# A change to a kernel

A Trainium2 kernel in raw Bass. Each change is traced through the code before it is run; then its result is given, and at the end why.

## The inputs

From the reference program:

~~~python
kernel_name = 'mk_seq_preln_d1_jaxref_r4_c6da50'
_drawn_inputs = setup_inputs
def setup_inputs(seed: int=0):
    np.random.seed(seed)
    _w = jnp.asarray
    def _L0_attn_setup():
        import jax, jax.numpy as jnp
        import numpy as np
        B, T, D = (4, 1024, 256)
        HD = 64
        H = D // HD
        C = 64
        key = jax.random.key(seed)
        k1, k2, k3 = jax.random.split(key, 3)
        out = jax.random.normal(k1, (B, T, D), jnp.float32)
        W_write = jax.random.normal(k2, (D, D), jnp.float32) * 0.03
        W_read = jax.random.normal(k3, (D, D), jnp.float32) * 0.03
        decay = jnp.full((H,), 4.6, jnp.float32)
        log_alpha = jnp.log(jnp.full((H,), 0.03, jnp.float32))
        return {'out': out, 'W_write': W_write, 'W_read': W_read, 'decay': decay, 'log_alpha': log_alpha}
    _L0_attn_in = _L0_attn_setup()
    def _L0_ffn_setup():
        import jax, jax.numpy as jnp
        import numpy as np
        NUM_EXPERTS = 8
        TOP_K = 2
        key = jax.random.key(seed)
        ks = jax.random.split(key, 6)
        B, S, D, F = (2, 512, 256, 1024)
        E = NUM_EXPERTS
        sd = 1.0 / np.sqrt(D)
        sf = 1.0 / np.sqrt(F)
        return {'x': jax.random.normal(ks[0], (B, S, D), dtype=jnp.float32), 'gate_w': jax.random.normal(ks[1], (E, D), dtype=jnp.float32) * sd, 'w1': jax.random.uniform(ks[2], (F, E, D), dtype=jnp.float32, minval=-sd, maxval=sd), 'b1': jax.random.uniform(ks[3], (E, F), dtype=jnp.float32, minval=-sd, maxval=sd), 'w2': jax.random.uniform(ks[4], (D, E, F), dtype=jnp.float32, minval=-sf, maxval=sf), 'b2': jax.random.uniform(ks[5], (E, D), dtype=jnp.float32, minval=-sf, maxval=sf)}
    _L0_ffn_in = _L0_ffn_setup()
    _d = {'L0_attn_out': _L0_attn_in['out'], 'L0_attn_W_write': _L0_attn_in['W_write'], 'L0_attn_W_read': _L0_attn_in['W_read'], 'L0_attn_decay': _L0_attn_in['decay'], 'L0_attn_log_alpha': _L0_attn_in['log_alpha'], 'L0_ffn_gate_w': _L0_ffn_in['gate_w'], 'L0_ffn_w1': _L0_ffn_in['w1'], 'L0_ffn_b1': _L0_ffn_in['b1'], 'L0_ffn_w2': _L0_ffn_in['w2'], 'L0_ffn_b2': _L0_ffn_in['b2']}
    _x0 = _d['L0_attn_out']
    _d['L0_attn_out'] = jax.random.normal(jax.random.fold_in(jax.random.key(seed), 1), (2, 2048, 256), dtype=_x0.dtype)
    del _x0
    return _d
def setup_inputs(seed=0):
    import zlib
    import numpy as np
    out = dict(_drawn_inputs(seed))
    spreads = {'L0_attn_decay': (4.599999904632568, 0.2), 'L0_attn_log_alpha': (-3.5065579414367676, 0.2)}
    factors = {'L0_ffn_b1': 8.0, 'L0_ffn_b2': 8.0}
    for name, (base, spread) in spreads.items():
        noise = np.random.default_rng([zlib.crc32(name.encode()), seed]).standard_normal(out[name].shape)
        drawn = base * np.exp(spread * noise) if base else spread * noise
        out[name] = jnp.asarray(drawn.astype(out[name].dtype))
    for name, factor in factors.items():
        out[name] = (out[name] * factor).astype(out[name].dtype)
    return out
~~~

## The kernel

This version passes the check below. Parts that the changes do not touch are left out, as marked.

~~~python
from contextlib import ExitStack
import numpy as np
import concourse.bass as bass
from concourse import mybir
F32 = mybir.dt.float32
F16 = mybir.dt.float16
BF16 = mybir.dt.bfloat16
I32 = mybir.dt.int32
U32 = mybir.dt.uint32
ALU = mybir.AluOpType
ACT = mybir.ActivationFunctionType
AX = mybir.AxisListType
P = 128
B, T, D = 2, 2048, 256
H, HD = 4, 64
E, F = 8, 1024
KD = D // P
# ... lines 18 to 29 left out
ROW = D + E + 1
# ... lines 31 to 56 left out
CONST = {}
# ... lines 58 to 61 left out
    CONST[_name] = (_at, _width)
    _at += _width
NCONST = _at
# ... lines 65 to 88 left out
def build(nc, x, w_write, w_read, decay, log_alpha, gate_w, experts, b1, b2, const, out):
    with ExitStack() as ctx:
        def sb(name, shape, dt=F32):
            return ctx.enter_context(nc.sbuf_tensor(name, shape, dt))
        def sem(name):
            return ctx.enter_context(nc.semaphore(name))
        sent = nc.dram_tensor("sent_rows", (E * CAP, ROW), F32, kind="Internal").ap()
        x_rows = x.rearrange("b t d -> (b t) d")
        weights = sb("weights", [P, (NPIECE + AHEAD) * PIECE])
        halves = weights[:].bitcast(F16)
        consts = sb("consts", [P, NCONST])
        def const_of(name, rows=P):
            a, w = CONST[name]
            return consts[0:rows, a:a + w]
        ident = const_of("ident")
        before = const_of("before")
        before16 = sb("before16", [P, P], BF16)
        ones16 = sb("ones16", [P, P], BF16)
        ww16 = sb("ww16", [P, 2, KD * D], F16)
        wwT16 = ww16[:].rearrange("p h (k d) -> p h k d", k=KD)
        wrT = sb("wrT", [P, KD, D])
        gateT = sb("gateT", [P, KD, E])
        gam = sb("gam", [P, H])
        lng = sb("lng", [P, H + KD])
        alphas = sb("alphas", [P, H + KD])
        decayM = sb("decayM", [P, 2, KD, P])
        decayQ = sb("decayQ", [P, KD, P])
        decayK = sb("decayK", [P, H])
        decayC = sb("decayC", [P, KD])
# ... lines 118 to 121 left out
        base = sb("base", [P, E])
        token_i = sb("token_i", [P, 2 * NCH], I32)
        pad = sb("pad", [P, 2, ROW])
        padrow_i = sb("padrow_i", [P, 2], I32)
# ... lines 126 to 129 left out
        zrow = compare[:, 0:2 * D]
        tab_i = sb("tab_i", [P, 2 * NT], I32)
# ... lines 132 to 146 left out
        xt = carve(2 * 2 * D).rearrange("p (s b d) -> p s b d", s=2, b=2)
        xn = carve(2 * 2 * D).rearrange("p (s b d) -> p s b d", s=2, b=2)
        xnT = carve(2 * 2 * KD * (P + 1)).bitcast(F16).rearrange("p (h s b k t) -> p h s b k t", h=2, s=2, b=2, k=KD)
        keys = carve(2 * 2 * D).rearrange("p (s b d) -> p s b d", s=2, b=2)
        queries = carve(2 * 2 * D).rearrange("p (s b k t) -> p s b k t", s=2, b=2, k=KD)
        vals = carve(2 * D).rearrange("p (b d) -> p b d", b=2)
        scores = carve(2 * H * P).rearrange("p (b s k t) -> p b s k t", b=2, s=2, k=KD)
        state = carve(B * KD * HD).rearrange("p (b k i) -> p b k i", b=2, k=KD)
        end_early = at[0]
        res = carve(4 * 2 * D)
        readsT = carve(2 * 2 * KD * (P + 1)).rearrange("p (s b k t) -> p s b k t", s=2, b=2, k=KD)
        xmT = carve(2 * D).rearrange("p (b k t) -> p b k t", b=2, k=KD)
# ... lines 159 to 164 stand in the diff
        turned = carve(2 * 2 * KD * TILE // 2).bitcast(F16).rearrange("p (s h k t) -> p s h k t", s=2, h=2, k=KD)
        b2_cur = carve(2 * D).rearrange("p (s d) -> p s d", s=2)
        act = carve(2 * 2 * TILE).rearrange("p (s w) -> p s w", s=2)
        h_hi = carve(4 * TILE).bitcast(F16).rearrange("p (s w) -> p s w", s=4)
        h_lo = carve(4 * TILE).bitcast(F16).rearrange("p (s w) -> p s w", s=4)
        yout = carve(4 * D).rearrange("p (s d) -> p s d", s=4)
# ... lines 171 to 180 left out
        stats1 = by_batch(small(B * 6))
        moments1 = by_batch(small(B * 2))
        rs1, shift1, gain1 = ([small(B) for _ in range(2)] for _ in range(3))
# ... lines 184 to 193 left out
        slot_i = small(ROWS * B * 2, I32).rearrange("p (s w) -> p s w", s=ROWS)
# ... lines 195 to 220 left out
        const_in = sem("const_in")
        decay_in = sem("decay_in")
        proj_in = sem("proj_in")
        read_in = sem("read_in")
        gate_in = sem("gate_in")
        setup_act = sem("setup_act")
# ... lines 227 to 232 stand in the diff
        zrow_out = sem("zrow_out")
        S = {n: sem(n) for n in (
            "stats1_done", "moments1_done", "ve1_done", "rs1_done", "shift1_done", "gain1_done", "xn_done", "xT_ps", "xT_done", "xcol_done", "xlo_done",
            "res_done", "keys_done", "queries_done", "val_ps", "val_done", "score_ps", "score_done",
# ... lines 237 to 241 left out
        early_done = sem("early_done")
        wide_done = sem("wide_done")
        half_done = sem("half_done")
        table_step = sem("table_step")
        pad_out = sem("pad_out")
        padrow_done = sem("padrow_done")
        pad_sent = sem("pad_sent")
        b2_in = [sem(f"b2_in{s}") for s in range(2)]
        tile_ld = [sem(f"tile_ld{s}") for s in range(4)]
        rows_ld = [sem(f"rows_ld{s}") for s in range(2)]
        S2 = {n: sem(n) for n in ("gate_done", "turned_done", "thi_done", "tlo_done", "prep_done", "h_ps", "act_done", "hhi_done", "hhi_act_done", "split_done", "l2_done", "ylow_done", "ybias_done",
                                  "yout_done", "last_ps")}
        added = sem("added")
        block = ctx.enter_context(nc.Block())
        def active(n, lag):
            return 0 <= n - lag < NCH
        def reached(eng, name, n):
            if n >= 0:
                eng.wait_ge(S[name], n + 1)
        def loaded(eng, slot_sem, n, par):
            if n >= 0:
                eng.wait_ge(slot_sem, (n - par) * 8 + 16)
# ... lines 264 to 273 left out
        def res_of(n):
            a = (n % 4) * (B * D)
            return res[:, a:a + B * D].rearrange("p (b d) -> p b d", b=B)
        def both(rows, n):
            return rows[0:B * T, :].rearrange("(b t) d -> t b d", b=B)[n * P:(n + 1) * P]
# ... lines 279 to 298 left out
        def _(sp):
            def load_x(n, par):
                reached(sp, "res_done", n - 2)
                reached(sp, "xn_done", n - 2)
                sp.dma_start(xt[:, par], both(x_rows, n)).then_inc(x_in[par], 16)
# ... lines 304 to 309 stand in the diff
            sp.dma_start(b1T[:], b1).then_inc(gate_in, 16)
            def load_piece(j):
                reached(sp, "wlo_done", j - 4)
                o = (j + AHEAD) * PIECE
# ... lines 314 to 320 stand in the diff
                        load_piece(j)
                if n == 3:
                    sp.wait_ge(setup_pool, 3)
                    sp.dma_start(out[TOK:TOK + TILE, :].rearrange("(p c) d -> p (c d)", c=2),
                                 zrow).then_inc(zrow_out, 16)
                if n == NCH + 1:
                    sp.wait_ge(early_done, 1)
                    for m in range(NCH - LAG - ROWS, NCH - LAG):
                        scattered(sp, m)
                    for name in ("res_done", "xT_ps"):
                        reached(sp, name, NCH - 1)
                    reached(sp, "keys_done", NCH - 2)
                    load_rows(0)
                    load_rows(1)
                if active(n, 3):
                    m = n - 3
                    reached(sp, "x1_done", m)
                    if active(n, 1):
                        reached(sp, "res_done", m + 2)
                    sp.dma_start(both(out, m), res_of(m)).then_inc(x1_out[1 - par], 16)
                if n >= PACED:
                    for j, passed in zip(splits(n + 1), ("score_ps", "read_ps", "read_ps")):
                        reached(sp, passed, n - 2)
                        load_piece(j)
            def load_rows(i):
                came(sp, "turned_done", i - 2)
                n = rows_of(i)
                r = sp.value_load(tile_row_i[0:1, i:i + 1], min_val=0, max_val=E * CAP - n)
                for q in range(NQ):
                    sp.dma_start(tile_rows[q * SQ:(q + 1) * SQ, i % 2, 0:n * KD].rearrange("j (g c) -> j g c", c=KD * SQ),
                                 sent[bass.ds(r, n), q * KD * SQ:(q + 1) * KD * SQ].rearrange("(g j) c -> j g c", j=SQ)
                                 ).then_inc(rows_ld[i % 2], 16)
                added_unit(sp, UNIT[i + 1] - 9)
                for c, u in enumerate(units(i)):
                    sp.dma_start(tile_in[:, u % 8], sent[bass.ds(r + c * P, P), D:ROW]).then_inc(tile_ld[i % 4], 16)
            def load_bias(i):
                came(sp, "ybias_done", UNIT[max(i - 1, 0)] - 1)
                e = sp.value_load(tile_exp_i[0:1, i:i + 1], min_val=0, max_val=E - 1)
                sp.dma_start(b2_cur[:, i % 2], b2[bass.ds(e, 1), :].to_broadcast([P, D])).then_inc(b2_in[i % 2], 16)
            stage_one(step, 0)
            step(NCH + 2)
            for name in ("val_ps", "score_ps"):
                reached(sp, name, NCH - 1)
            load_bias(0)
            for i in range(2, NT):
                if i == NE:
                    for e in range(E - 1):
                        sp.dma_start(sent[e * CAP:e * CAP + TILE, :].rearrange("(p c) w -> p (c w)", c=2),
                                     pad[:].rearrange("p c w -> p (c w)")).then_inc(pad_out, 16)
                    sp.wait_ge(wide_done, 1)
                    for m in range(NCH - ROWS, NCH):
                        scattered(sp, m)
                    sp.wait_ge(pad_out, 16 * (E - 1))
                    sp.wait_ge(pad_sent, 32)
                if i == NE + 1:
                    sp.wait_ge(half_done, 1)
# ... lines 377 to 380 left out
        def _(pool):
            pool.memset(minus_half[:], -0.5).then_inc(setup_pool, 1)
            pool.memset(zcol[:], 0.0)
            pool.memset(state[:], 0.0)
            last = pool.memset(readsT[:, 0, :, :, 0:1], 0.0)
            last.then_inc(setup_pool, 1)
# ... lines 387 to 394 stand in the diff
                        (3, moments2, ve2, rs2, shift2, "moments2_done", "ve2_done", "rs2_done", "shift2_done",
                         "xm_done", 0)):
                    if active(n, lag):
# ... lines 398 to 400 left out
                        pool.tensor_scalar(ve, moments[:, :, 1], EPS, None, ALU.add)
                        pool.tensor_scalar(shift, moments[:, :, 0], -1.0, None, ALU.mult).then_inc(S[mid], 1)
# ... lines 403 to 405 left out
                        pool.tensor_tensor(shift, shift, rs, ALU.mult).then_inc(S[last], 1)
                if active(n, 5):
# ... lines 408 to 410 left out
                    for b in range(B):
                        for k in range(2):
                            at_bk = slot_i[:, m % ROWS, 2 * b + k:2 * b + k + 1]
                            pool.indirect_dma_start(
# ... lines 415 to 422 stand in the diff
                            out=sent, out_offset=bass.IndirectOffsetOnAxis(ap=padrow_i[:, c:c + 1], axis=0),
                            in_=pad[:, c, :], in_offset=None).then_inc(pad_sent, 16)
            stage_one(step, 0)
            def add(i):
# ... lines 427 to 434 left out
                for u in units(i):
                    came(pool, "ybias_done", u)
                    at_u = tile_in[:, u % 8, E:E + 1].bitcast(I32)
# ... lines 438 to 448 left out
        def _(a):
            for src, dst in ((decay, gam), (log_alpha, alphas)):
                a.dma_start(dst[:, 0:H], src.rearrange("(a h) -> a h", a=1).to_broadcast([P, H])).then_inc(decay_in, 16)
            a.wait_ge(decay_in, 32)
            a.activation(gam[:], gam[:], ACT.Exp, scale=-1.0).then_inc(setup_act, 1)
            a.wait_ge(setup_dve, 3)
            a.activation(lng[:, 0:H], gam[:], ACT.Ln).then_inc(setup_act, 1)
# ... lines 456 to 466 stand in the diff
                                        bias=alphas[:, h:h + 1])
                last.then_inc(setup_act, 1)
            def split_high(j):
                a.wait_ge(w_in[j % 4], 16 * (j // 4 + 1))
                reached(a, "wlo_done", j - AHEAD)
                a.activation(halves[:, j * 2 * PIECE:j * 2 * PIECE + PIECE], weights[:, (j + AHEAD) * PIECE:(j + AHEAD + 1) * PIECE],
                             ACT.Copy, scale=WSCALE).then_inc(S["whi_done"], 1)
# ... lines 474 to 485 left out
            def exponential(m):
                reached(a, "shifted_done", m)
                a.activation(shifted, shifted, ACT.Exp).then_inc(S["exp_done"], 1)
            def late_exponential():
                reached(a, "shifted_done", NCH - 1)
                a.activation(late_shifted[:], late_shifted[:], ACT.Exp).then_inc(S["exp_done"], 2)
            def ready_gelu():
                a.activation(warm[:], zcol[:, 0], ACT.Gelu_apprx_tanh)
# ... lines 494 to 500 stand in the diff
                                        bias=shift2[:, b:b + 1])
                last.then_inc(S["xm_done"], 1)
            def chunk_keys(m):
                s = m % 2
                reached(a, "xn_done", m)
                reached(a, "state_ps", m - 2)
                for h in range(H):
                    d = slice(h * HD, (h + 1) * HD)
                    last = a.activation(keys[:, s, :, d], xn[:, s, :, d], ACT.Copy,
                                        scale=decayK[:, h:h + 1])
                last.then_inc(S["keys_done"], 1)
            def chunk_values(m):
# ... lines 513 to 515 left out
                a.activation(vals, ps_val, ACT.Copy, scale=1.0 / WSCALE).then_inc(S["val_done"], 1)
            def chunk_normalise(m):
                s = m % 2
                reached(a, "shift1_done", m)
# ... lines 520 to 526 stand in the diff
            def reads_high(m):
                s = m % 2
                reached(a, "read_ps", m)
# ... lines 530 to 542 left out
            def last_column(m):
# ... lines 544 to 547 left out
                for k in range(KD):
                    src = zcol[:, 0:B] if m == NCH else ps_xT_of(m)[:, :, k, 0:1]
                    a.activation(queries[:, s, :, k, P - 1:P], src, ACT.Copy, scale=decayQ[:, k, P - 1:P])
                src = zcol[:] if m == NCH else ps_xT_of(m)[:, :, :, 0:1].rearrange("p b k t -> p (b k) t")
                a.activation(xnT[:, 0, s, :, :, P:P + 1].rearrange("p b k t -> p (b k) t"), src,
                             ACT.Copy).then_inc(S["xcol_done"], 1)
            def chunk_residual(m):
                s = m % 2
# ... lines 556 to 562 stand in the diff
                if 1 < n <= NCH + 1:
                    last_column(n - 1)
                if active(n, 1):
# ... lines 566 to 568 left out
                if active(n, 1):
                    chunk_residual(n - 1)
                if active(n, 5):
                    exponential(n - 5)
                if 1 <= n < NCH:
                    chunk_keys(n - 1)
                for j in splits(n)[1:2] if len(splits(n)) > 2 else ():
                    split_high(j)
                if active(n, 2):
                    chunk_values(n - 2)
                if active(n, 4):
# ... lines 580 to 582 left out
                if active(n, 0):
# ... lines 584 to 586 left out
                if active(n, 3):
                    normalise(n - 3)
                if n == NCH + 1:
# ... lines 590 to 606 stand in the diff
                came(a, "h_ps", g)
                if g == GROUP[i]:
                    came(a, "prep_done", i)
# ... lines 610 to 615 left out
                for m in range(per):
                    mm = per * (g - GROUP[i]) + m
                    last = a.activation(act[:, g % 2, m * n:(m + 1) * n], ps_h[:, g % 2, m * n:(m + 1) * n],
                                        ACT.Gelu_apprx_tanh, scale=1.0 / WSCALE, bias=b1_cur[:, i % 2, mm:mm + 1])
                last.then_inc(S2["act_done"], 1)
            def gated_bias(i):
# ... lines 622 to 624 left out
                for u in units(i):
                    a.activation(yout[:, u % 4], b2_cur[:, i % 2], ACT.Copy,
                                 scale=gate_cur[:, u % 8:u % 8 + 1]).then_inc(S2["yout_done"], 1)
# ... lines 628 to 656 left out
        def _(v):
            v.memset(ones16[:], 1.0).then_inc(setup_dve, 1)
            def split_low(j):
                reached(v, "whi_done", j)
                v.scalar_tensor_tensor(out=halves[:, j * 2 * PIECE + PIECE:(j + 1) * 2 * PIECE],
                                       in0=weights[:, (j + AHEAD) * PIECE:(j + AHEAD + 1) * PIECE], scalar=WSCALE,
                                       in1=halves[:, j * 2 * PIECE:j * 2 * PIECE + PIECE], op0=ALU.mult,
                                       op1=ALU.subtract).then_inc(S["wlo_done"], 1)
            def moments(n):
                reached(v, "stats1_done", n)
                reached(v, "ve1_done", n - 1)
                for b in range(B):
                    last = v.bn_aggr(moments1[:, b], stats1[:, b])
                last.then_inc(S["moments1_done"], 1)
# ... lines 671 to 681 left out
            def choose(m):
                reached(v, "top_at_done", m)
                v.tensor_tensor(pick[:], const_of("experts").unsqueeze(1).unsqueeze(1).to_broadcast([P, B, 2, E]),
# ... lines 685 to 689 left out
            def weigh_gates(m):
# ... lines 691 to 693 left out
                v.tensor_tensor(masked, shifted, mask[:], ALU.mult).then_inc(S["masked_done"], 1)
            def late_place(m):
                reached(v, "rank_ps", m)
                reached(v, "base_done", m - 1)
                v.tensor_tensor(slots, ps_rank, base[:].unsqueeze(1).to_broadcast([P, B, E]),
                                ALU.add).then_inc(S["slots_done"], 1)
                scattered(v, m - ROWS)
                v.tensor_copy(row[:, m % ROWS, :, ROW - 1].bitcast(I32),
                              token_i[:, 2 * m:2 * m + 2]).then_inc(S["token_done"], 1)
                reached(v, "slots_done", m)
                v.tensor_tensor(base[:], ps_total, base[:], ALU.add).then_inc(S["base_done"], 1)
                v.tensor_tensor(picked[:], pick[:], slots.unsqueeze(2).to_broadcast([P, B, 2, E]),
                                ALU.mult).then_inc(S["picked_done"], 1)
# ... lines 707 to 710 left out
            def late_gates():
# ... lines 712 to 716 left out
                v.tensor_tensor(late_masked[:], by_chunk, late_mask[:], ALU.mult).then_inc(S["masked_done"], 2)
# ... lines 718 to 721 left out
                for m in (LATE, NCH - 1):
                    scattered(v, m - ROWS)
                    c = m - LATE
                    v.tensor_tensor(row[:, m % ROWS, :, D:D + E], late_masked[:, c],
                                    late_rsum[:, c * B:(c + 1) * B].unsqueeze(2).to_broadcast([P, B, E]),
                                    ALU.mult).then_inc(S["gates_done"], 1)
# ... lines 728 to 733 stand in the diff
                v.reciprocal(rsum, esum).then_inc(S["rsum_done"], 1)
                reached(v, "slots_done", m)
                v.tensor_tensor(base[:], ps_total, base[:], ALU.add).then_inc(S["base_done"], 1)
                v.tensor_tensor(picked[:], pick[:], slots.unsqueeze(2).to_broadcast([P, B, 2, E]),
                                ALU.mult).then_inc(S["picked_done"], 1)
# ... lines 739 to 741 left out
                v.tensor_tensor(row[:, m % ROWS, :, D:D + E], masked, rsum.unsqueeze(2).to_broadcast([P, B, E]),
                                ALU.mult).then_inc(S["gates_done"], 1)
                v.tensor_copy(row[:, m % ROWS, :, ROW - 1].bitcast(I32),
                              token_i[:, 2 * m:2 * m + 2]).then_inc(S["token_done"], 1)
# ... lines 746 to 749 left out
            def residual(m):
                reached(v, "proj_ps", m)
                reached(v, "res_done", m)
                v.tensor_tensor(res_of(m), ps_proj, res_of(m), ALU.add).then_inc(S["x1_done"], 1)
            def residual_stats(m):
                reached(v, "moments2_done", m - 1)
                reached(v, "x1_done", m)
                for b in range(B):
                    last = v.bn_stats(stats2[:, b], res_of(m)[:, b])
# ... lines 759 to 767 left out
                reached(v, "top_at_done", m - 1)
                v.tensor_copy(logit, ps_logit).then_inc(S["logit_done"], 1)
# ... lines 770 to 778 stand in the diff
                reached(v, "read_ps", m)
                reached(v, "state_done", m - 1)
                for k in range(KD):
                    last = v.scalar_tensor_tensor(out=state[:, :, k], in0=state[:, :, k], scalar=decayC[:, k:k + 1],
                                                  in1=ps_state[:, :, k], op0=ALU.mult, op1=ALU.add)
# ... lines 784 to 798 left out
            def weigh_scores(m):
                reached(v, "score_ps", m)
                reached(v, "read_ps", m - 1)
                for b in range(B):
                    last = v.tensor_tensor(scores[:, b].rearrange("p s k t -> p s (k t)"), ps_score[:, :, b],
                                           decayM[:].rearrange("p s k t -> p s (k t)"), ALU.mult)
                last.then_inc(S["score_done"], 1)
# ... lines 806 to 812 stand in the diff
                                           decayQ[:, :, 0:P - 1], ALU.mult)
                last.then_inc(S["queries_done"], 1)
            def step(n):
                if n == NCH:
                    early_count()
                if active(n, 0):
                    chunk_stats(n)
                if active(n, 5):
                    largest(n - 5)
                if active(n, 3):
                    carry(n - 3)
                if active(n, 0):
                    moments(n)
                if active(n, 5):
                    choose(n - 5)
                if active(n, 1):
# ... lines 829 to 833 left out
                if active(n, 1):
                    chunk_queries(n - 1)
                if active(n, 3):
# ... lines 837 to 839 left out
                if active(n, 3):
                    residual_stats(n - 3)
                if active(n, 5):
                    weigh_gates(n - 5)
                if active(n, 3):
# ... lines 845 to 847 left out
                if active(n, 2):
                    weigh_scores(n - 2)
                if active(n, 5):
                    place(n - 5)
                if active(n, 4):
# ... lines 853 to 867 left out
            def count_full(rows, steps, n):
                c3 = cmp[:, 0:E * n].rearrange("p (e j) -> p e j", e=E)
                link(v.tensor_tensor(c3, rows.unsqueeze(2).to_broadcast([P, E, n]),
                                     const_of(steps).unsqueeze(1).to_broadcast([P, E, n]), ALU.is_gt))
# ... lines 872 to 880 left out
                link(v.scalar_tensor_tensor(out=spare, in0=base[:], scalar=float(1 - TILE), in1=const_of("region"),
                                            op0=ALU.add, op1=ALU.subtract))
# ... lines 883 to 902 left out
                v.scalar_tensor_tensor(out=firsts, in0=firsts, scalar=float(TILE), in1=const_of("region"),
                                       op0=ALU.mult, op1=ALU.add)
# ... lines 905 to 977 left out
            def prepare(i):
# ... lines 979 to 993 left out
                for u in units(i):
                    last = v.tensor_scalar(gate_scaled[:, u % 8:u % 8 + 1], gate_cur[:, u % 8:u % 8 + 1], 1.0 / WSCALE,
                                           None, ALU.mult)
# ... lines 997 to 1018 left out
            def finish(i):
                came(v, "yout_done", UNIT[i + 1] - 1)
                came(v, "l2_done", GROUP[i + 1] - 1)
                for u in units(i):
                    v.scalar_tensor_tensor(out=yout[:, u % 4], in0=ps_y[u % 4][:, 1],
                                           scalar=gate_scaled[:, u % 8:u % 8 + 1], in1=yout[:, u % 4], op0=ALU.mult,
                                           op1=ALU.add).then_inc(S2["ylow_done"], 1)
                for u in units(i):
                    came(v, "ylow_done", u)
                    v.scalar_tensor_tensor(out=yout[:, u % 4], in0=ps_y[u % 4][:, 0],
                                           scalar=gate_scaled[:, u % 8:u % 8 + 1], in1=yout[:, u % 4], op0=ALU.mult,
                                           op1=ALU.add).then_inc(S2["ybias_done"], 1)
            def finish_last():
                came(v, "yout_done", UNIT[NT] - 1)
                for c, u in enumerate(units(NT - 1)):
                    v.wait_ge(S2["last_ps"], c + 1)
                    for part, signal in ((1, "ylow_done"), (0, "ybias_done")):
                        if part == 0:
                            came(v, "ylow_done", u)
                        v.scalar_tensor_tensor(out=yout[:, u % 4], in0=ps_y[u % 4][:, part],
                                               scalar=gate_scaled[:, u % 8:u % 8 + 1], in1=yout[:, u % 4], op0=ALU.mult,
                                               op1=ALU.add).then_inc(S2[signal], 1)
            def forget():
                v.wait_ge(setup_act, 1)
                v.tensor_scalar(gam[:], gam[:], 1.0, None, ALU.add).then_inc(setup_dve, 1)
                v.wait_ge(setup_dve, 2)
                v.reciprocal(gam[:], gam[:]).then_inc(setup_dve, 1)
            def spread_heads():
                for got, table in ((1, alphas), (2, lng)):
                    v.wait_ge(setup_act, got)
                    for side in range(2):
# ... lines 1050 to 1066 stand in the diff
                for b in range(B):
# ... lines 1068 to 1081 stand in the diff
            def projections_low():
# ... lines 1083 to 1095 stand in the diff
            chunk_stats(1)
# ... lines 1097 to 1114 stand in the diff
                split_low(j)
            stage_one(step, 3)
            m = NCH - 3
# ... lines 1118 to 1189 left out
        def _(pe):
            three = [(k, x, w) for k in range(KD) for x, w in HIGH_LOW]
            def keep_warm(times):
                for _ in range(times):
                    pe.matmul(psum[:, 6, 0:P], ones16[:], ones16[:], start=True, stop=True)
# ... lines 1195 to 1219 left out
                        last = pe.matmul(ps_logit[:, b], xmT[:, b, k], gateT[:, k], start=(k == 0),
                                         stop=(k == KD - 1))
                last.then_inc(S["logit_ps"], 1)
# ... lines 1223 to 1229 stand in the diff
                pe.matmul(ps_rank, before16[:], mask_of(m), start=True, stop=True)
                pe.matmul(ps_rank[:, 1], ones16[:], mask_of(m)[:, 0], start=False, stop=True, skip_group_check=True)
                pe.matmul(ps_total, ones16[:], mask_of(m)[:, 0], start=True, stop=False)
                pe.matmul(ps_total, ones16[:], mask_of(m)[:, 1], start=False, stop=True).then_inc(S["rank_ps"], 1)
            def turn_chunk(m):
# ... lines 1235 to 1238 left out
                for b in range(B):
                    for k in range(KD):
                        last = pe.transpose(ps_xT_of(m)[:, b, k], xn[:, s, b, k * P:(k + 1) * P], ident)
                last.then_inc(S["xT_ps"], 1)
            def weigh(m):
# ... lines 1244 to 1246 left out
                for b in range(B):
                    for side in range(2):
                        d = slice(side * HD, (side + 1) * HD)
                        for k in range(KD):
                            for at, (x, y) in enumerate(HIGH_LOW):
                                last = pe.matmul(ps_score[:, side, b, k * P:(k + 1) * P],
# ... lines 1253 to 1255 left out
            def values(m):
# ... lines 1257 to 1259 left out
                if m == 0:
                    pe.wait_ge(setup_dve, 9)
# ... lines 1262 to 1266 left out
            def reads(m):
# ... lines 1268 to 1271 left out
                if m == 0:
                    pe.wait_ge(setup_pool, 2)
                reached(pe, "score_done", m)
                reached(pe, "read_done", m - 1)
                for b in range(B):
                    for k in range(KD):
                        for side in range(2):
                            h = 2 * k + side
                            pe.matmul(ps_read[side * HD:(side + 1) * HD, b, k], vals[:, b, h * HD:(h + 1) * HD],
                                      scores[:, b, side, k], start=(b == 0 and k == 0), stop=True,
                                      skip_group_check=True)
                for b in range(B):
                    for k in range(KD):
                        for side in range(2):
                            d = slice(side * HD, (side + 1) * HD)
# ... lines 1287 to 1289 left out
            def states(m):
# ... lines 1291 to 1294 left out
                for b in range(B):
                    for h in range(H):
# ... lines 1297 to 1300 left out
            def step(n):
                if active(n, 1):
                    turn_chunk(n - 1)
                if active(n, 3):
                    project(n - 3)
                if active(n, 4):
                    turn_normed(n - 4)
                if active(n, 2):
                    values(n - 2)
                if active(n, 2):
                    weigh(n - 2)
                if active(n, 5):
# ... lines 1313 to 1315 left out
                if active(n, 4):
                    score_experts(n - 4)
# ... lines 1318 to 1328 stand in the diff
            states(0)
            stage_one(step, 3)
            def w1_of(e, k, lo, m):
                return halves[:, bass.ds(e * EW + ((2 * k + lo) * PIECE + m * P), P)]
            def w2_of(e, m):
                both_halves = halves[:, bass.ds(e * EW + (2 * (2 + m // 4) * PIECE + m % 4 * D), 2 * PIECE)]
                return both_halves.rearrange("p (l c) -> p l c", l=2)[:, :, 0:D]
# ... lines 1336 to 1449 left out
~~~

## The check

Each version is built for the chip and then run in the instruction-level simulator with its race detector on. The run must end, and the outputs must be finite and agree with the reference within bounds. A version can fail by a data race, a semaphore race, a deadlock, NaN or inf, wrong values, a read of memory that it has not written, or a refusal by the build. The simulator fills memory that was never written with NaN and refuses most reads of bytes that still belong to an earlier tile.

## Change 1, to the kernel above

~~~diff
--- before.py
+++ after.py
@@ -159,6 +159,8 @@
         row_words = carve(ROWS * 2 * ROW)
         row = row_words.rearrange("p (s b w) -> p s b w", s=ROWS, b=2)
         ww_words = row_words[:, 0:KD * D]
+        third_x = row_words[:, 4 * ROW:4 * ROW + 2 * D].rearrange("p (b d) -> p b d", b=2)
+        x_of = lambda m: third_x if m == 2 else xt[:, m % 2]
         end_one = at[0]
         at[0] = 0
         tile_rows = carve(2 * 4 * TILE // 2).rearrange("p (s w) -> p s w", s=2)
@@ -227,6 +229,9 @@
         setup_dve = sem("setup_dve")
         setup_pool = sem("setup_pool")
         x_in = [sem(f"x_in{s}") for s in range(2)]
+        third_in = sem("third_in")
+        decay_masked = sem("decay_masked")
+        casts_done = sem("casts_done")
         w_in = [sem(f"w_in{s}") for s in range(4)]
         row_out = [sem(f"row_out{s}") for s in range(ROWS)]
         x1_out = [sem(f"x1_out{s}") for s in range(2)]
@@ -304,6 +309,7 @@
             load_x(0, 0)
             load_x(1, 1)
             sp.dma_start(consts[:], const).then_inc(const_in, 16)
+            sp.dma_start(third_x, both(x_rows, 2)).then_inc(third_in, 16)
             sp.dma_start(ww_words, w_write.rearrange("p k d -> p (k d)")).then_inc(proj_in, 16)
             sp.dma_start(wrT[:], w_read).then_inc(read_in, 16)
             sp.dma_start(gateT[:], gate_w).then_inc(gate_in, 16)
@@ -314,7 +320,7 @@
                 sp.dma_start(weights[:, o:o + PIECE], experts[j]).then_inc(w_in[j % 4], 16)
             def step(n):
                 par = n % 2
-                if active(n + 1, 0) and n > 0:
+                if active(n + 1, 0) and n > 1:
                     load_x(n + 1, 1 - par)
                 if n < PACED:
                     for j in splits(n + 1):
@@ -387,8 +393,34 @@
             pool.memset(zrow, 0.0).then_inc(setup_pool, 1)
             pool.memset(pad[:], 0.0).then_inc(setup_pool, 1)
             pool.wait_ge(setup_pool, 1)
+            def mask_decay():
+                pool.wait_ge(const_in, 16)
+                pool.wait_ge(setup_act, 4)
+                for side in range(2):
+                    for k in range(KD):
+                        pool.tensor_tensor(decayM[:, side, k, :], decayM[:, side, k, :], before,
+                                           ALU.mult).then_inc(decay_masked, 1)
+            def first_residual(m):
+                s = m % 2
+                pool.tensor_scalar(gain1[s], rs1[s], 1.0, None, ALU.add).then_inc(S["gain1_done"], 1)
+                reached(pool, "gain1_done", m)
+                for b in range(B):
+                    last = pool.tensor_scalar(res_of(m)[:, b], xt[:, s, b], gain1[s][:, b:b + 1], shift1[s][:, b:b + 1],
+                                              ALU.mult, ALU.add)
+                last.then_inc(S["res_done"], 1)
+            def casts():
+                pool.tensor_copy(base[:], const_of("region")).then_inc(casts_done, 1)
+                pool.tensor_copy(token_i[:], const_of("token")).then_inc(casts_done, 1)
+                pool.tensor_copy(before16[:], before).then_inc(casts_done, 1)
+                pool.wait_ge(setup_pool, 4)
+                for c in range(2):
+                    a0 = CONST["padtoken"][0] + c
+                    pool.tensor_copy(pad[:, c, ROW - 1:ROW].bitcast(I32), consts[:, a0:a0 + 1]).then_inc(casts_done, 1)
+                pool.tensor_copy(padrow_i[:], const_of("padrow")).then_inc(padrow_done, 1)
             def step(n):
                 par = n % 2
+                if n == 2:
+                    first_residual(0)
                 for lag, moments, ve, rs, shift, got, mid, end, last, used, ago in (
                         (0, moments1, ve1, rs1[par], shift1[par], "moments1_done", "ve1_done", "rs1_done",
                          "shift1_done", "res_done", 1),
@@ -415,8 +447,10 @@
                                 out=sent, out_offset=bass.IndirectOffsetOnAxis(ap=at_bk, axis=0),
                                 in_=row[:, m % ROWS, b, :], in_offset=None).then_inc(row_out[m % ROWS], 16)
                 if n == 2:
-                    pool.wait_ge(setup_pool, 4)
-                    pool.wait_ge(setup_dve, 14)
+                    mask_decay()
+                    first_residual(1)
+                    casts()
+                    pool.wait_ge(casts_done, 5)
                     pool.wait_ge(padrow_done, 1)
                     for c in range(2):
                         pool.indirect_dma_start(
@@ -456,11 +490,12 @@
             a.wait_ge(setup_act, 2)
             a.wait_ge(const_in, 16)
             a.activation(decayK[:], lng[:, 0:H], ACT.Exp, scale=const_of("left")).then_inc(setup_act, 1)
-            a.wait_ge(setup_dve, 7)
-            for k in range(KD):
-                a.activation(decayQ[:, k, :], const_of("index"), ACT.Exp, scale=lng[:, H + k:H + k + 1],
-                             bias=alphas[:, H + k:H + k + 1]).then_inc(setup_act, 1)
-            a.activation(decayC[:], lng[:, H:H + KD], ACT.Exp, scale=float(P)).then_inc(setup_act, 1)
+            def fades():
+                a.wait_ge(setup_dve, 7)
+                for k in range(KD):
+                    a.activation(decayQ[:, k, :], const_of("index"), ACT.Exp, scale=lng[:, H + k:H + k + 1],
+                                 bias=alphas[:, H + k:H + k + 1]).then_inc(setup_act, 1)
+                a.activation(decayC[:], lng[:, H:H + KD], ACT.Exp, scale=float(P)).then_inc(setup_act, 1)
             def decay_table():
                 for h in range(H):
                     last = a.activation(decayM[:, h % 2, h // 2, :], const_of("gap"), ACT.Exp, scale=lng[:, h:h + 1],
@@ -494,7 +529,7 @@
             def normalise(m):
                 reached(a, "shift2_done", m)
                 if m < 2:
-                    a.wait_ge(setup_dve, 14)
+                    a.wait_ge(setup_dve, 9)
                 scattered(a, m - ROWS)
                 for b in range(B):
                     last = a.activation(row[:, m % ROWS, b, 0:D], res_of(m)[:, b], ACT.Identity, scale=rs2[:, b:b + 1],
@@ -520,7 +555,7 @@
                 reached(a, "keys_done", m - 2)
                 reached(a, "xT_ps", m - 2)
                 for b in range(B):
-                    last = a.activation(xn[:, s, b], xt[:, s, b], ACT.Identity, scale=rs1[s][:, b:b + 1],
+                    last = a.activation(xn[:, s, b], x_of(m)[:, b], ACT.Identity, scale=rs1[s][:, b:b + 1],
                                         bias=shift1[s][:, b:b + 1])
                 last.then_inc(S["xn_done"], 1)
                 a.activation(gain1[s], rs1[s], ACT.Copy, bias=1.0).then_inc(S["gain1_done"], 1)
@@ -556,7 +591,7 @@
                 reached(a, "gain1_done", m)
                 loaded(a, x1_out[s], m - 4, s)
                 for b in range(B):
-                    last = a.activation(res_of(m)[:, b], xt[:, s, b], ACT.Identity, scale=gain1[s][:, b:b + 1],
+                    last = a.activation(res_of(m)[:, b], x_of(m)[:, b], ACT.Identity, scale=gain1[s][:, b:b + 1],
                                         bias=shift1[s][:, b:b + 1])
                 last.then_inc(S["res_done"], 1)
             def step(n):
@@ -590,17 +625,18 @@
                     exponential(NCH - 3)
                 if active(n, 2):
                     reads_high(n - 2)
+            decay_table()
             chunk_high(0)
             chunk_high(1)
-            a.wait_ge(setup_act, 6)
+            fades()
+            a.wait_ge(setup_act, 7)
             last_column(1)
-            decay_table()
             chunk_keys(0)
             chunk_values(0)
             chunk_normalise(2)
-            chunk_keys(1)
             split_high(0)
             reads_high(0)
+            chunk_keys(1)
             stage_one(step, 3)
             def gelu(g):
                 i = GROUP_TILE[g]
@@ -728,6 +764,8 @@
             def place(m):
                 reached(v, "rank_ps", m)
                 reached(v, "base_done", m - 1)
+                if m == 0:
+                    v.wait_ge(casts_done, 2)
                 v.tensor_tensor(slots, ps_rank, base[:].unsqueeze(1).to_broadcast([P, B, E]),
                                 ALU.add).then_inc(S["slots_done"], 1)
                 reached(v, "esum_done", m)
@@ -770,9 +808,12 @@
             def chunk_stats(m):
                 s = m % 2
                 reached(v, "moments1_done", m - 1)
-                loaded(v, x_in[s], m, s)
-                for b in range(B):
-                    last = v.bn_stats(stats1[:, b], xt[:, s, b])
+                if m == 2:
+                    v.wait_ge(third_in, 16)
+                else:
+                    v.wait_ge(x_in[s], 16 * (m // 2 + 1 - (m > 2 and s == 0)))
+                for b in range(B):
+                    last = v.bn_stats(stats1[:, b], x_of(m)[:, b])
                 last.then_inc(S["stats1_done"], 1)
             def carry(m):
                 reached(v, "state_ps", m)
@@ -806,7 +847,7 @@
             def chunk_queries(m):
                 s = m % 2
                 if m == 0:
-                    v.wait_ge(setup_act, 6)
+                    v.wait_ge(setup_act, 7)
                 reached(v, "read_ps", m - 2)
                 for b in range(B):
                     last = v.tensor_tensor(queries[:, s, b, :, 0:P - 1], ps_xT_of(m)[:, b, :, 1:P],
@@ -1050,17 +1091,6 @@
                         rows = slice(side * HD, (side + 1) * HD)
                         v.tensor_copy(table[rows, H:H + KD],
                                       table[rows, 0:H].rearrange("p (k s) -> p k s", s=2)[:, :, side]).then_inc(setup_dve, 1)
-            def casts():
-                v.wait_ge(const_in, 16)
-                v.tensor_copy(base[:], const_of("region")).then_inc(setup_dve, 1)
-                v.tensor_copy(token_i[:], const_of("token")).then_inc(setup_dve, 1)
-                v.tensor_copy(before16[:], before).then_inc(setup_dve, 1)
-                v.wait_ge(setup_pool, 4)
-                for c in range(2):
-                    a0 = CONST["padtoken"][0] + c
-                    v.tensor_copy(pad[:, c, ROW - 1:ROW].bitcast(I32), consts[:, a0:a0 + 1]).then_inc(setup_dve, 1)
-                v.tensor_copy(padrow_i[:], const_of("padrow")).then_inc(padrow_done, 1)
-                v.wait_ge(setup_dve, 14)
             def first_normalise(m):
                 s = m % 2
                 reached(v, "shift1_done", m)
@@ -1068,14 +1098,6 @@
                     last = v.tensor_scalar(xn[:, s, b], xt[:, s, b], rs1[s][:, b:b + 1], shift1[s][:, b:b + 1],
                                            ALU.mult, ALU.add)
                 last.then_inc(S["xn_done"], 1)
-            def first_residual(m):
-                s = m % 2
-                v.tensor_scalar(gain1[s], rs1[s], 1.0, None, ALU.add).then_inc(S["gain1_done"], 1)
-                reached(v, "gain1_done", m)
-                for b in range(B):
-                    last = v.tensor_scalar(res_of(m)[:, b], xt[:, s, b], gain1[s][:, b:b + 1], shift1[s][:, b:b + 1],
-                                           ALU.mult, ALU.add)
-                last.then_inc(S["res_done"], 1)
             def projections_high():
                 v.wait_ge(proj_in, 16)
                 v.tensor_scalar(ww16[:, 0], ww_words, WSCALE, None, ALU.mult).then_inc(setup_dve, 1)
@@ -1083,13 +1105,6 @@
                 v.wait_ge(setup_dve, 8)
                 v.scalar_tensor_tensor(out=ww16[:, 1], in0=ww_words, scalar=WSCALE, in1=ww16[:, 0], op0=ALU.mult,
                                        op1=ALU.subtract).then_inc(setup_dve, 1)
-            def mask_decay():
-                v.wait_ge(setup_act, 7)
-                for side in range(2):
-                    for k in range(KD):
-                        v.tensor_tensor(decayM[:, side, k, :], decayM[:, side, k, :], before,
-                                        ALU.mult).then_inc(setup_dve, 1)
-                v.wait_ge(setup_dve, 18)
             chunk_stats(0)
             moments(0)
             forget()
@@ -1097,18 +1112,15 @@
             moments(1)
             first_normalise(0)
             spread_heads()
-            first_residual(0)
+            chunk_stats(2)
             first_normalise(1)
+            moments(2)
             chunk_low(0)
-            first_residual(1)
             projections_high()
             chunk_low(1)
             projections_low()
-            casts()
-            chunk_stats(2)
-            moments(2)
             chunk_queries(0)
-            mask_decay()
+            v.wait_ge(decay_masked, 4)
             weigh_scores(0)
             chunk_queries(1)
             for j in splits(2):
@@ -1223,7 +1235,7 @@
             def rank(m):
                 reached(pe, "mask_done", m)
                 if m == 0:
-                    pe.wait_ge(setup_dve, 18)
+                    pe.wait_ge(casts_done, 3)
                 reached(pe, "x1_done", min(m + 2, NCH - 1))
                 if m > NCH - LAG:
                     reached(pe, "base_done", m - 1)
@@ -1318,11 +1330,12 @@
                 if active(n, 2):
                     reads(n - 2)
             pe.wait_ge(setup_dve, 1)
-            keep_warm(96)
+            keep_warm(86)
             pe.wait_ge(const_in, 16)
             turn_chunk(0)
+            keep_warm(12)
             turn_chunk(1)
-            keep_warm(30)
+            keep_warm(16)
             weigh(0)
             values(0)
             reads(0)
~~~

### Trace

1. Inventory, in diff order.
- `third_x` is `row_words` words 4·265=1060 to 1572; `x_of(2)` selects it.
- New semaphores: `third_in`, `decay_masked`, `casts_done`.
- SP: chunk 2 goes into `third_x`; `load_x` at n=1 is dropped (`n > 1`).
- Pool: gains `mask_decay`, `first_residual`, `casts`. Residual 0 opens step 2; the rest closes it.
- ACT: `decay_table` moves before `chunk_high`; `fades` holds decayQ/decayC; `normalise` waits setup_dve 9; `chunk_keys(1)` moves after `reads_high(0)`; `x_of` is used.
- DVE: `place(0)` waits casts_done 2; `chunk_stats` gets new waits; `chunk_queries(0)` waits setup_act 7; three helpers leave; `chunk_stats(2)` and `moments(2)` move up.
- PE: `rank(0)` waits casts_done 3; the `keep_warm` counts change.

2. Does `third_x` collide with other users of the row words? `ww_words` covers 0 to 512, inside slot 0 (530 words). Slot 2 spans 1060 to 1590, so `third_x` fits slot 2 if ROWS is at least 3 (its value is left out). The first slot-2 writer shown is `normalise(2)` on ACT, after `shift2_done` for 2, which follows residual 2. The readers (`chunk_stats(2)`, `chunk_normalise(2)`, `chunk_residual(2)`) all come before that. Closed.

3. Input counts. `chunk_stats`: m=0 and m=1 wait 16, m=3 waits 16·2=32. For m=4 the value is 16·(2+1−1)=32, and slot 0 has then received chunks 0 and 4, which gives 32. For m=14 it is 16·(7+1−1)=112, for chunks 0, 4, 6, 8, 10, 12, 14: seven loads. The arithmetic holds.

4. setup_act after the move: exp 1, Ln 2, decayK 3, decay_table 4, decayQ 5 and 6, decayC 7. `mask_decay` waits 4 and `chunk_queries(0)` waits 7, both right. `decay_table` reads `lng` and `alphas` columns 0 to 3. `spread_heads` writes columns 4 and 5 only, so running before setup_dve 7 is harmless. ACT's own `setup_act, 2` and `const_in` waits stand before it.

5. setup_dve: memset 1, `forget` 2 and 3, `spread_heads` 4 to 7, high projection 8, low projection 9. `normalise` writes row slot 0 over `ww_words`; its wait for 9 covers the last read. `casts_done` runs base 1, token 2, before16 3, pad 4 and 5. `place` needs two, `rank` three, the pad scatter five; all agree. `normalise` reads none of those cast tables in the printed lines.

6. Removed waits. DVE's `const_in` wait leaves with `casts`; Pool now has it in `mask_decay`, ahead of `casts`. `choose` uses `const_of("experts")` much later, and DVE has `decay_masked` 4, which follows Pool's `const_in` wait. Pool operands are all SBUF, so PSUM access is not a problem.

7. Pool reading `xt[:, s]`: Pool has already waited `moments1_done` for 0 and 1, whose DVE chain includes `x_in`. `shift1` is Pool's own; the `gain1_done` wait inside `first_residual` follows it in Pool order, and each core works on its own partitions.

8. Does Pool step 2 overwrite `rs1[0]` and `shift1[0]` while DVE's `first_normalise(0)` reads them? Pool must see the chunk-2 moments first, and `moments(2)` stands after `first_normalise(0)` and `first_normalise(1)` on the strict-FIFO DVE queue. Ordered.

9. Who increments `gain1_done`? Pool for chunk 0 and chunk 1, then ACT in `chunk_normalise(2)`: `a.activation(gain1[s], rs1[s], ACT.Copy, bias=1.0).then_inc(S["gain1_done"], 1)`. Is ACT's increment after Pool's second? `chunk_normalise(2)` waits `shift1_done` ≥3, `keys_done` ≥1 and `xT_ps` ≥1. The third `shift1_done` comes from the lag loop of Pool step 2. `mask_decay()` and `first_residual(1)` stand after that loop, so `shift1_done` proves nothing about chunk 1's gain. Before the change, DVE ran `first_residual(1)` ahead of `moments(2)`, so `shift1_done` for 2 did cover it.

10. Does another ACT wait supply the order? `chunk_keys(0)` needs `xn_done`; `chunk_values(0)` needs `val_ps`, where PE `values(0)` shows setup_dve 9 and follows `weigh(0)`. DVE's `decay_masked` 4 reaches only `mask_decay`, which is still ahead of `first_residual(1)`. No printed wait ahead of `chunk_normalise(2)`'s gain leads from chunk 1's gain or residual to ACT.

11. Consequence: `reached(pool, "gain1_done", 1)` waits for 2. The count can be 1 from Pool's chunk 0 plus 1 from ACT's chunk 2 while Pool's own chunk-1 gain is unfinished. Two different increments can meet that wait. The likely timing favours Pool, since ACT must first get through `chunk_high` and the projection chain, but nothing enforces it.

12. `res_done` does not have the same defect. ACT `chunk_residual(2)` waits `gain1_done` ≥3, which needs chunk 1's gain but not its residual. Pool's second `res_done` and ACT's third are ordered through SP's load of piece 1. SP's `load_x(3, 1)` waits for ≥2 before SP loads piece 1, and ACT's `split_high(1)` waits for that piece ahead of `chunk_residual(2)`, so ACT's cannot meet SP's wait. `reads_high(0)` chains through `score_done` to `decay_masked` only.

13. Deadlock: Pool step 2 waits on `moments(2)`, which DVE issues before its `decay_masked` wait; `decay_table` depends on nothing from Pool step 2. `chunk_keys(1)` is not needed by `reads(0)`, which uses vals and scores. No cycle.

14. Weighing: buffers, counts and operands hold up. The fault is that two engines increment `gain1_done` without order around a wait for 2. The values would come out right on the probable schedule, and the data race on `gain1` is only the consequence of a wait being met early. The forecast is that the detector reports a semaphore race first.

Verdict before the run: it fails with a semaphore race (chance of passing: 14 in 100).

### Result

The version failed with a semaphore race.

~~~text
SemaphoreRace: Activation (I-3785) increments semaphore 129:gain1_done from 2 to 3 and is not ordered after Pool (I-2860)'s wait for it >= 2, which can be met by Pool (I-2858) (incremented it to 2) and also by this update: on hardware the wait may pass after either.
~~~

## Trying a fix

Steps 9 to 11 found this: semaphore 129, `gain1_done`. Pool's I-2858 and I-2860 are chunk 1's gain and its wait; Activation's I-3785 is chunk 2's gain. A wait in `chunk_normalise(2)` for Pool's second `res_done` orders both counts.

~~~diff
--- before.py
+++ after.py
@@ -559,4 +559,6 @@
                                         bias=shift1[s][:, b:b + 1])
                 last.then_inc(S["xn_done"], 1)
+                if m == 2:
+                    reached(a, "res_done", 1)
                 a.activation(gain1[s], rs1[s], ACT.Copy, bias=1.0).then_inc(S["gain1_done"], 1)
             def reads_high(m):
~~~

Only Pool can bring `res_done` to 2, and it does so after its wait on `gain1_done`. ACT's later increments of both semaphores therefore follow Pool's. No cycle appears: Pool's `mask_decay` needs setup_act 4, which ACT gives before this point, and `moments(2)` needs nothing from `chunk_normalise(2)`. The remaining risk is another fault of the large move, hidden behind the first message, perhaps in a left-out wait. Chance of passing: 77 in 100.

The patched version passed the check.

The run confirms that both orders now hold in the simulator; the patched version was not run on a chip. The patch cures the fault. It holds ACT's gain for chunk 2 until Pool's residual for chunk 1 is done, more than `gain1_done` alone needs, and gives up that overlap. By the printed code, `reached(a, "gain1_done", 1)` there and `reached(a, "res_done", 1)` in `chunk_residual(2)` would also order both counts; that pair was not run.

## Why change 1 failed

A wait for at least a count is safe from an increment that is ordered after the wait, or after the increments that the wait counted; this rule is settled from the tools' source. Before the change, DVE ran `first_residual(1)` ahead of `moments(2)`, so the `shift1_done` that ACT awaits covered it.

Harm from the reported pair on a chip is unclear. An early pass removes the only completion wait between Pool's write and read of `gain1[1]`, and the Trainium skill's GPSIMD page says completion holds back whatever waits on the semaphore, not the next Pool instruction. Each core here reads only partitions it wrote itself.

The trace in hindsight. The forecast of a semaphore race was right. Steps 9 and 11 decided it, and they hold. The result settles step 11's doubt about likely timing: in the run Pool's increment came first, and the missing order alone was enough.

Step 12's `res_done` is not in the message. It is no fault: ACT's third `res_done` follows Pool's second through SP's load of piece 1, and in the patched version by the added wait too. No run tested that order alone.

Step 2 depends on the unprinted ROWS, step 7 on the partly left-out Pool loop, and step 12 on the unprinted PIECES.

To carry over. When work that increments a counting semaphore moves to another engine or later in its queue, check that every later increment of that semaphore by another engine is still ordered after each wait on the lower counts, or after the increments that the wait counted. A wait on a signal that the moved work used to precede gives that order only if the work still precedes the signal.
